# A change to a kernel

A Trainium2 kernel in raw Bass. Each change is traced through the code before it is run; then its result is given, and at the end why.

## The inputs

From the reference program:

~~~python
kernel_name = 'mk_xattn_ffn_d2_seqx_r4_1d6c0f'
~~~

The reference program's inputs, by name, type and shape:

~~~text
x: float32 [16, 128, 256]
ctx_1024: float32 [16, 128, 256]
fside_Bx16xSxS2_0: float32 [16, 16, 128, 128]
fside_SxS2_0: float32 [128, 128]
mask_BxS2_bf0: bool [16, 128]
mask_SxS2_bk0: bool [128, 128]
L0_xattn_Wq: float32 [256, 256]
L0_xattn_bq: float32 [256]
L0_xattn_Wk: float32 [256, 256]
L0_xattn_bk: float32 [256]
L0_xattn_Wv: float32 [256, 256]
L0_xattn_bv: float32 [256]
L0_xattn_Wo: float32 [256, 256]
L0_xattn_bo: float32 [256]
L0_ffn_gate_w: float32 [14, 256]
L0_ffn_w1: float32 [14, 256, 512]
L0_ffn_b1: float32 [14, 512]
L0_ffn_w2: float32 [14, 512, 256]
L0_ffn_b2: float32 [14, 256]
L1_xattn_Wq: float32 [256, 256]
L1_xattn_Wk: float32 [256, 256]
L1_xattn_Wv: float32 [256, 256]
L1_xattn_Wo: float32 [256, 256]
L1_ffn_Wfc_s: float32 [256, 1024]
L1_ffn_bfc_s: float32 [1024]
L1_ffn_Wproj_s: float32 [1024, 256]
L1_ffn_bproj_s: float32 [256]
L1_ffn_Wr: float32 [256, 8]
L1_ffn_Wfc: float32 [8, 256, 1024]
L1_ffn_bfc: float32 [8, 1024]
L1_ffn_Wproj: float32 [8, 1024, 256]
L1_ffn_bproj: float32 [8, 256]
~~~

## The kernel

This version passes the check below. Parts that the changes do not touch are left out, as marked.

~~~python
from contextlib import ExitStack
import concourse.bass as bass
from concourse import mybir
F32 = mybir.dt.float32
I32 = mybir.dt.int32
U32 = mybir.dt.uint32
U8 = mybir.dt.uint8
ALU = mybir.AluOpType
ACT = mybir.ActivationFunctionType
AX = mybir.AxisListType
P = 128
B = 16
D = 256
DC = D // P
H = 16
HD = D // H
HG = 4
NG = H // HG
VW = 2 * HD
BIG = 3.0e38
ROUND = 1.5 * 2.0 ** 23
EPS = 1e-5
TOPK = 2
PIECE = 512
# ... lines 25 to 30 stand in the diff
STORE_ORDER = (0, 1, 10, 2, 11, 3, 4, 12, 5, 13, 6, 7, 14, 8, 9, 15)
def max_slots(experts):
    return (TOPK * B * P + experts * (P - 1)) // P
class Moe:
    def __init__(self, layer, experts, hidden, w1, w2, b2, act):
        self.layer, self.E, self.F, self.w1, self.w2, self.b2, self.act = layer, experts, hidden, w1, w2, b2, act
        self.FC = hidden // P
# ... lines 38 to 40 left out
def build(nc, a, out):
    with ExitStack() as top:
        top.enter_context(nc.allow_non_contiguous_dma(reason="small tables of the router"))
        names, phase_sems = [0], []
        def sem(name):
            names[0] += 1
            phase_sems.append(nc.alloc_semaphore(f"{name}_{names[0]}"))
            return phase_sems[-1]
# ... lines 49 to 59 left out
        c["X"] = sb("X", [P, B, D])
        c["Hn"] = sb("Hn", [P, B, D])
        c["mhalf"] = sb("mhalf", [P, B])
        c["LG1"] = sb("LG1", [P, B, 8])
        c["ident"] = sb("ident", [P, P])
        c["before"] = sb("before", [P, P])
        c["ones"] = sb("ones", [P, P])
        c["vecT1"] = sb("vecT1", [P, 72])
# ... lines 68 to 78 left out
        with ExitStack() as keep:
# ... lines 80 to 101 left out
            shared = shared_weights(nc, alloc(top, "right"), moe1)
            attention1(nc, sem, alloc, a, c, routing, shared, moe1)
# ... lines 104 to 107 left out
        shared_expert(nc, sem, alloc, c, moe1, routing, weights, shared)
        end_phase()
        experts(nc, sem, alloc, c, moe1, routing, weights, shared, out)
        end_phase()
def attention0(nc, sem, alloc, a, c, weights, moe):
    E = moe.E
    with ExitStack() as stack:
        sb = alloc(stack)
        two, groups = range(2), range(NG)
# ... lines 117 to 122 left out
        U = sb("U", [P, H, P])
# ... lines 124 to 148 left out
        bank = [stack.enter_context(nc.psum_tensor(f"attn0_bank{i}", [P, 512], F32)) for i in range(8)]
        S, TE, O, IN, Y = bank[0:4], bank[4], bank[5], bank[6], bank[7]
        K, HT = S[0], S[1]
        w_bank = [TE, S[2], O, O, S[2], S[3], S[2], S[3]]
        table0, table1 = Y, S[0]
# ... lines 154 to 166 left out
        mn_ready, e_ready, et_done, eT_ready, o_done = (
            [sem(f"{name}{g}") for g in groups] for name in ("mn_ready", "e_ready", "et_done", "eT_ready", "o_done"))
# ... lines 169 to 172 left out
        ve_ready, rs_ready, nm_ready, h_ready = sem("ve_ready"), sem("rs_ready"), sem("nm_ready"), sem("h_ready")
# ... lines 174 to 185 left out
        def scores_of(h):
            return S[(h % 8) // 2][:, (2 * (h // 8) + h % 2) * P:(2 * (h // 8) + h % 2 + 1) * P]
        def group_of(b):
            return next(g for g, (first, last) in enumerate(LN_GROUPS) if first <= b < last)
        @block.sync
        def _(sp):
            def load_x(g):
                some = slice(*LN_GROUPS[g])
                sp.dma_start(c["X"][:, some], a["x"].rearrange("b t d -> t b d")[:, some]).then_inc(x_loaded[g], 16)
# ... lines 195 to 209 left out
            def store_h(b):
                sp.wait_ge(h_ready, b + 1)
                sp.dma_start(token_rows(c["hn"], b), c["Hn"][:, b]).then_inc(c["hn_stored"][0], 16)
# ... lines 213 to 227 left out
            for b in range(2, B):
                sp.wait_ge(in_done, b - 1)
                load_ctx(b)
                for half in two:
                    sp.wait_ge(mn_ready[2 * half + 1], b - 1)
# ... lines 233 to 238 left out
            for half in two:
                sp.wait_ge(mn_ready[2 * half + 1], B - 1)
# ... lines 241 to 245 left out
        def _(pool):
# ... lines 247 to 256 left out
                pool.tensor_scalar(xn[b % 2][:], c["X"][:, b], c["rstd"][:, b:b + 1], c["nmr"][:, b:b + 1],
                                   ALU.mult, ALU.add).then_inc(xn_ready, 1)
            def add_bo(b):
# ... lines 260 to 262 left out
                pool.tensor_tensor(c["X"][:, b], c["X"][:, b], c["bo"][:], ALU.add).then_inc(xb_ready, 1)
            def bias(b, half):
# ... lines 265 to 269 left out
            def layer_norm(b):
# ... lines 271 to 277 left out
                pool.tensor_scalar(c["Hn"][:, b], c["X"][:, b], rs[:], nm[:], ALU.mult, ALU.add).then_inc(h_ready, 1)
# ... lines 279 to 318 left out
        def _(pe):
            def turn_w(m):
# ... lines 321 to 323 left out
                elif m in (4, 5):
                    pe.wait_ge(mn_ready[3], B)
# ... lines 326 to 339 left out
            def turn_vec1():
                pe.wait_ge(late_loaded, 16 * 4)
                pe.wait_ge(mn_ready[2], B)
                pe.transpose(table1[:, 0:72], vec1[:], c["ident"][0:72, 0:72]).then_inc(vec1_turned, 1)
# ... lines 344 to 366 left out
            def project_k(b):
                if b == 0:
                    pe.wait_ge(w_ready, 2)
                else:
                    pe.wait_ge(mn_ready[0], b)
                    pe.wait_ge(mn_ready[2], b)
# ... lines 373 to 388 left out
            def scores(b):
# ... lines 390 to 392 left out
                if b >= 1:
                    pe.wait_ge(mn_ready[1], b)
                    pe.wait_ge(mn_ready[3], b)
# ... lines 396 to 403 left out
            def turn_e(b, g):
                pe.wait_ge(e_ready[g], b + 1)
                if g >= 1:
                    pe.wait_ge(eT_ready[g - 1], b + 1)
                elif b >= 1:
                    pe.wait_ge(eT_ready[3], b)
# ... lines 410 to 412 left out
            def outputs(b, g):
# ... lines 414 to 419 left out
                pe.wait_ge(eT_ready[g], b + 1)
# ... lines 421 to 443 left out
            def turn_h(b):
                pe.wait_ge(h_ready, b + 1)
                if has(b + 3):
                    pe.wait_ge(mn_ready[0], b + 4)
                    pe.wait_ge(mn_ready[2], b + 4)
# ... lines 449 to 513 left out
        def _(act):
# ... lines 515 to 526 left out
            def in_out(b):
# ... lines 528 to 530 left out
                act.activation(xcT[b % 2][:].rearrange("p c t -> p (c t)"), IN[:], ACT.Copy).then_inc(xcT_ready, 1)
            def q_out(b):
# ... lines 533 to 537 left out
                for ch in range(DC):
                    last = act.activation(qT[b % 2][:, ch], IN[:, ch * P:(ch + 1) * P], ACT.Identity,
                                          bias=c["bqs"][:, ch:ch + 1], scale=scale)
                last.then_inc(q_ready, 1)
            def exps(b, g):
                act.wait_ge(mn_ready[g], b + 1)
# ... lines 544 to 548 left out
            def et_out(b, g):
# ... lines 550 to 552 left out
                act.activation(ET[:, HG * g:HG * g + HG].rearrange("p h t -> p (h t)"), TE[:], ACT.Copy
                               ).then_inc(eT_ready[g], 1)
# ... lines 555 to 586 left out
        def _(dve):
            def ln_scales(g):
                first, end = LN_GROUPS[g]
# ... lines 590 to 599 left out
                dve.tensor_scalar(c["nmr"][:, first:end], c["MV"][:, first:end, 1], EPS, None, ALU.add).then_inc(var_ready, 1)
            def mask(first, end, step):
# ... lines 602 to 604 left out
                dve.tensor_tensor(amb[:, some], amb[:, some], bcast(amh[:].rearrange("p (o s) -> p o s", o=1), [P, end - first, P]),
                                  ALU.add).then_inc(amb_ready, 1)
            def tables():
                dve.wait_ge(made, 3)
                dve.tensor_reduce(c["side"][:], c["hmask"][:].rearrange("p (r j) -> p j r", j=2), AX.X, ALU.add
# ... lines 610 to 614 left out
            def second_mask():
# ... lines 616 to 619 left out
                dve.tensor_reduce(c["rowany"][:], m1f[:], AX.X, ALU.max)
            def vec1_out():
                dve.wait_ge(vec1_turned, 1)
                dve.tensor_copy(c["vecT1"][:], table1[:, 0:72])
# ... lines 624 to 636 left out
            def v_out(b):
# ... lines 638 to 643 left out
                dve.tensor_tensor(vaug[b % 2][:, :, 0:HD], Y[:, 0:D].rearrange("p (h d) -> p h d", d=HD),
                                  c["bv"][:].rearrange("p (h d) -> p h d", d=HD), ALU.add).then_inc(v_ready, 1)
            def minima(b, g):
# ... lines 647 to 650 left out
                for h in range(HG * g, HG * g + HG):
                    last = dve.tensor_tensor_reduce(U[:, h], scores_of(h), fs[b % 2][:, h],
                                                    -twice, BIG, ALU.add, ALU.min, mn[b % 2][:, h:h + 1])
                last.then_inc(mn_ready[g], 1)
            def et_out(b):
# ... lines 656 to 659 left out
                dve.tensor_copy(ET[:, HG * g:HG * g + HG].rearrange("p h t -> p (h t)"), TE[:]).then_inc(eT_ready[g], 1)
# ... lines 661 to 675 left out
            def turned(b):
# ... lines 677 to 679 left out
                dve.tensor_copy(onT[:].rearrange("p c t -> p (c t)"), Y[:, 0:D]).then_inc(onT_ready, 1)
            def residual(b):
                dve.wait_ge(wo_done, b + 1)
                dve.wait_ge(xb_ready, b + 1)
                dve.tensor_tensor(c["X"][:, b], c["X"][:, b], Y[:, 0:D], ALU.add).then_inc(x_ready, 1)
            def stats(b):
                dve.wait_ge(x_ready, b + 1)
                dve.bn_stats(st[:], c["X"][:, b]).then_inc(st_ready, 1)
                dve.wait_ge(st_ready, b + 1)
                if b >= 2:
                    dve.wait_ge(h_ready, b - 1)
                dve.bn_aggr(mv[b % 2][:], st[:]).then_inc(mv_ready, 1)
            def logits_out(b):
                dve.wait_ge(lg_done, b + 1)
                dve.tensor_copy(LG[:, b], IN[:, 0:E]).then_inc(lg_ready, 1)
# ... lines 695 to 737 left out
def attention1(nc, sem, alloc, a, c, routing, shared, moe):
    E = moe.E
    with ExitStack() as stack:
        sb = alloc(stack)
        two, groups = range(2), range(NG)
# ... lines 743 to 749 left out
        U = sb("U", [P, H, P])
# ... lines 751 to 759 left out
        mv, mva = ([sb(f"{name}{i}", [P, 2]) for i in two] for name in ("mv", "mva"))
        ve, vea = sb("ve", [P, 1]), sb("vea", [P, 1])
        rs, rsa = sb("rs", [P, 1]), sb("rsa", [P, 1])
        nm, nma = sb("nm", [P, 1]), sb("nma", [P, 1])
# ... lines 764 to 769 stand in the diff
        k_loaded, v_loaded = [sem(f"k_loaded{i}") for i in two], [sem(f"v_loaded{i}") for i in two]
        kzero_ready, vones_ready, v_ready = sem("kzero_ready"), sem("vones_ready"), sem("v_ready")
        y_got = [sem(f"y_got{i}") for i in range(4)]
        y1_ready, y12_ready, clip_ready, xadd_ready = sem("y1_ready"), sem("y12_ready"), sem("clip_ready"), sem("xadd_ready")
        sta_ready, mva_ready = sem("sta_ready"), sem("mva_ready")
# ... lines 775 to 780 stand in the diff
        rz_ready, on_ready = sem("rz_ready"), sem("on_ready")
        onT_done, onT_ready, wo_done = sem("onT_done"), sem("onT_ready"), sem("wo_done")
        x_ready, st_ready, mv_ready = sem("x_ready"), sem("st_ready"), sem("mv_ready")
        ve_ready, rs_ready, nm_ready, h_ready = sem("ve_ready"), sem("rs_ready"), sem("nm_ready"), sem("h_ready")
# ... lines 785 to 789 left out
        def scores_of(h):
            return S[(h % 8) // 2][:, (2 * (h // 8) + h % 2) * P:(2 * (h // 8) + h % 2 + 1) * P]
        @block.sync
        def _(sp):
# ... lines 794 to 797 left out
            def store_h(b):
                sp.wait_ge(h_ready, b + 1)
                sp.dma_start(token_rows(c["hn"], b), c["Hn"][:, b]).then_inc(c["hn_stored"][1], 16)
# ... lines 801 to 805 left out
            for b in range(B):
# ... lines 807 to 820 left out
                if b == 3:
                    load_shared(sp, a, shared)
# ... lines 823 to 825 left out
        def _(pool):
            def normed(b):
# ... lines 828 to 836 left out
                pool.tensor_scalar(xn[b % 2][:], c["X"][:, b], rsa[:], nma[:], ALU.mult, ALU.add).then_inc(xn_ready, 1)
            def layer_norm(b):
# ... lines 839 to 845 left out
                pool.tensor_scalar(c["Hn"][:, b], c["X"][:, b], rs[:], nm[:], ALU.mult, ALU.add).then_inc(h_ready, 1)
            def add_moe(b):
# ... lines 848 to 851 left out
                pool.tensor_tensor(c["X"][:, b], c["X"][:, b], y1, ALU.add).then_inc(xadd_ready, 1)
# ... lines 853 to 874 left out
        def _(pe):
            def bring(b):
# ... lines 877 to 881 left out
                for i in range(DC):
                    last = pe.transpose(IN[:, i * P:(i + 1) * P], xn[b % 2][:, i * P:(i + 1) * P], c["ident"][:])
                last.then_inc(in_done, 1)
            def project_q(b):
                pe.wait_ge(xT_ready, b + 1)
                for co in range(DC):
                    for ci in range(DC):
                        last = pe.matmul(IN[:, co * P:(co + 1) * P], wq[:, ci, co * P:(co + 1) * P], xT[b % 2][:, ci],
                                         start=(ci == 0), stop=(ci == DC - 1))
                last.then_inc(q_done, 1)
            def scores(b):
# ... lines 893 to 895 left out
                if b >= 1:
                    for g in groups:
                        pe.wait_ge(mn_ready[g], b)
                for ch in range(DC):
                    for r in range(4):
                        rows = slice(32 * r, 32 * r + 32)
                        last = pe.matmul(S[r][:, ch * 2 * P:(ch + 1) * 2 * P], qT[par][rows, ch],
                                         kside[par][rows, ch].rearrange("p j s -> p (j s)"), start=True, stop=True)
                last.then_inc(s_done, 1)
            def turn_e(b, g):
                pe.wait_ge(e_ready[g], b + 1)
                if g >= 1:
                    pe.wait_ge(eT_ready[g - 1], b + 1)
                elif b >= 1:
                    pe.wait_ge(eT_ready[3], b)
                for j in range(HG):
                    last = pe.transpose(TE[:, j * P:(j + 1) * P], E_[:, HG * g + j], c["ident"][:])
                last.then_inc(et_done[g], 1)
            def outputs(b, g):
# ... lines 915 to 918 left out
                pe.wait_ge(eT_ready[g], b + 1)
# ... lines 920 to 923 left out
            def turn_back(b):
                pe.wait_ge(oT_ready, b + 1)
                for g in groups:
                    last = pe.transpose(O[:, g * P:(g + 1) * P], oT[:, g], c["ident"][:])
                last.then_inc(ob_done, 1)
            def turn_out(b):
# ... lines 930 to 934 left out
                for i in range(DC):
                    last = pe.transpose(Y[:, i * P:(i + 1) * P], on[:, i * P:(i + 1) * P], c["ident"][:])
                last.then_inc(onT_done, 1)
            def project_out(b):
                pe.wait_ge(onT_ready, b + 1)
                for ci in range(DC):
                    last = pe.matmul(Y[:, 0:D], onT[:, ci], wo[:, ci], start=(ci == 0), stop=(ci == DC - 1))
                last.then_inc(wo_done, 1)
            def turn_h(b):
                pe.wait_ge(h_ready, b + 1)
                if has(b + 3):
                    pe.wait_ge(q_ready, b + 4)
                else:
                    pe.wait_ge(hT_ready, b)
# ... lines 949 to 954 stand in the diff
                    pe.wait_ge(x_ready, b + 2)
                else:
                    pe.wait_ge(lg_ready, b)
                for i in range(DC):
                    last = pe.matmul(Y[:, 0:E], hT[:, i], wr[:, i], start=(i == 0), stop=(i == DC - 1))
                last.then_inc(lg_done, 1)
# ... lines 961 to 974 stand in the diff
                    bring(b + 1)
                if has(b - 1):
                    for g in groups:
                        outputs(b - 1, g)
                if has(b):
# ... lines 980 to 989 stand in the diff
        def _(act):
            act.activation(warm[:], c["mhalf"][:, 0:1], ACT.Exp)
            def in_out(b):
                act.wait_ge(in_done, b + 1)
                if b >= 2:
                    act.wait_ge(q_done, b - 1)
                act.activation(xT[b % 2][:].rearrange("p c t -> p (c t)"), IN[:, 0:D], ACT.Copy).then_inc(xT_ready, 1)
            def q_out(b):
# ... lines 998 to 1000 left out
                act.activation(qT[b % 2][:].rearrange("p c t -> p (c t)"), IN[:, 0:D], ACT.Copy, scale=scale
                               ).then_inc(q_ready, 1)
            def exps(b, g):
                act.wait_ge(mn_ready[g], b + 1)
                if b >= 1:
                    act.wait_ge(et_done[g], b)
                for h in range(HG * g, HG * g + HG):
                    last = act.activation(E_[:, h], U[:, h], ACT.Exp, bias=mn[b % 2][:, h:h + 1], scale=-1.0)
                last.then_inc(e_ready[g], 1)
            def et_out(b, g):
# ... lines 1011 to 1013 left out
                act.activation(ET[:, HG * g:HG * g + HG].rearrange("p h t -> p (h t)"), TE[:], ACT.Copy
                               ).then_inc(eT_ready[g], 1)
            def turned(b):
                act.wait_ge(onT_done, b + 1)
                if b >= 1:
                    act.wait_ge(wo_done, b)
                act.activation(onT[:].rearrange("p c t -> p (c t)"), Y[:, 0:D], ACT.Copy).then_inc(onT_ready, 1)
            def h_out(b):
                act.wait_ge(hT_done, b + 1)
# ... lines 1023 to 1028 stand in the diff
                    exps(b - 1, 2)
                if has(b):
                    q_out(b)
                if has(b - 1):
                    et_out(b - 1, 1)
# ... lines 1034 to 1043 stand in the diff
                if has(b + 1):
                    in_out(b + 1)
        @block.vector
        def _(dve):
            def combine(b):
                y1, y2 = y[b % 4][:, 0], y[b % 4][:, 1]
                dve.wait_ge(y_got[b % 4], 16 * (b // 4) + 16)
                dve.scalar_tensor_tensor(y1, y1, routing["w12"][:, b, 0:1], c["Hn"][:, b], ALU.mult, ALU.add
# ... lines 1052 to 1055 left out
            def stats_ahead(b):
                dve.wait_ge(xadd_ready, b + 1)
                dve.bn_stats(sta[:], c["X"][:, b]).then_inc(sta_ready, 1)
# ... lines 1059 to 1062 left out
            def minima(b, g):
# ... lines 1064 to 1066 left out
                for h in range(HG * g, HG * g + HG):
                    last = dve.tensor_tensor_reduce(U[:, h], scores_of(h), c["M1"][:],
                                                    -1.0, BIG, ALU.add, ALU.min, mn[b % 2][:, h:h + 1])
                last.then_inc(mn_ready[g], 1)
            def et_out(b):
# ... lines 1072 to 1075 left out
                dve.tensor_copy(ET[:, HG * g:HG * g + HG].rearrange("p h t -> p (h t)"), TE[:]).then_inc(eT_ready[g], 1)
# ... lines 1077 to 1091 left out
            def residual(b):
                dve.wait_ge(wo_done, b + 1)
                dve.scalar_tensor_tensor(c["X"][:, b], Y[:, 0:D], c["rowany"][:, 0:1], c["X"][:, b], ALU.mult, ALU.add
                                         ).then_inc(x_ready, 1)
            def stats(b):
                dve.wait_ge(x_ready, b + 1)
                dve.bn_stats(st[:], c["X"][:, b]).then_inc(st_ready, 1)
                dve.wait_ge(st_ready, b + 1)
                if b >= 2:
                    dve.wait_ge(h_ready, b - 1)
                dve.bn_aggr(mv[b % 2][:], st[:]).then_inc(mv_ready, 1)
            def logits_out(b):
                dve.wait_ge(lg_done, b + 1)
                dve.tensor_copy(LG[:, b], Y[:, 0:E]).then_inc(lg_ready, 1)
            for b in range(-3, B + 3):
                if has(b - 1):
                    o_out(b - 1)
                if has(b - 3):
# ... lines 1110 to 1115 stand in the diff
                    divide(b - 1)
                if has(b + 2):
                    stats_ahead(b + 2)
                if has(b + 1):
# ... lines 1120 to 1122 left out
                    residual(b - 1)
                if has(b):
                    et_out(b)
                if has(b - 1):
# ... lines 1127 to 1132 stand in the diff
    return not isinstance(b, int) or b >= n
def upto(b, n):
    return not isinstance(b, int) or b <= n
def paired(eng, n, step, first=2):
    turns = (n - first - 2) // 2
    for i in range(first):
        step(i, i % 2, i // 2)
    with eng.Fori(0, turns) as i:
        step(i * 2 + first, 0, i + first // 2)
        step(i * 2 + first + 1, 1, i + first // 2)
    for i in range(first + 2 * turns, n):
# ... lines 1144 to 1151 left out
def shared_weights(nc, keep, moe):
    return {
        "w1": keep("w1_shared", [P, DC, moe.F]),
        "w2": keep("w2_shared", [P, moe.FC, D]),
        "bias": keep("bias_shared", [P, D]),
        "loaded": nc.alloc_semaphore("shared_loaded"),
    }
def load_shared(sp, a, shared):
    sp.dma_start(shared["w1"][:], a["L1_ffn_Wfc_s"].rearrange("(c p) f -> p c f", p=P)).then_inc(shared["loaded"], 16)
    sp.dma_start(shared["w2"][:], a["L1_ffn_Wproj_s"].rearrange("(c p) d -> p c d", p=P)).then_inc(shared["loaded"], 16)
    sp.dma_start(shared["bias"][:], bcast(a["L1_ffn_bproj_s"].rearrange("(o d) -> o d", o=1), [P, D])
                 ).then_inc(shared["loaded"], 16)
def expert_w2(nc, keep, moe):
    return {
        "w2": keep("w2", [P, moe.E * moe.FC * D]),
        "b2": keep("b2", [P, moe.E * D]),
        "rows": keep("rows", [P, 2, D]),
        "rows_loaded": [nc.alloc_semaphore(f"rows_loaded{moe.layer}_{i}") for i in range(2)],
        "loaded": nc.alloc_semaphore(f"weights_loaded{moe.layer}"),
        "b2_loaded": nc.alloc_semaphore(f"b2_loaded{moe.layer}"),
    }
def expert_w1(keep, moe, weights):
    weights["w1"] = keep("w1", [P, moe.E * DC * moe.F])
def load_w2(sp, moe, weights, e):
    sp.dma_start(weights["w2"][:, bass.ds(e * (moe.FC * D), moe.FC * D)].rearrange("p (c d) -> p c d", d=D),
                 moe.w2[e].rearrange("(c p) d -> p c d", p=P)).then_inc(weights["loaded"], 16)
def load_w1(sp, moe, weights, e):
    sp.dma_start(weights["w1"][:, e * DC * moe.F:(e + 1) * DC * moe.F].rearrange("p (c f) -> p c f", c=DC),
                 moe.w1[e].rearrange("(c p) f -> p c f", p=P)).then_inc(weights["loaded"], 16)
# ... lines 1181 to 1183 left out
def route_buffers(sb, moe, weights):
    E, S = moe.E, moe.slots
    spare = weights["rows"][:].rearrange("p i d -> p (i d)") if S * (E - 1) <= 2 * D else sb("cmp", [P, S * (E - 1)])[:]
    return {
        "cmp": spare[:, 0:S * (E - 1)].rearrange("p (s e) -> p s e", s=S),
# ... lines 1189 to 1192 left out
        "nslot": sb("nslot", [P, E]), "first": sb("first", [P, E]), "base": sb("base", [P, E]),
        "pos": sb("pos", [P, B, E]), "rowf": sb("rowf", [P, TOPK, B]),
        "expf": sb("expf", [P, S]),
        "iota_e": sb("iota_e", [P, E]), "iota_b": sb("iota_b", [P, B]), "iota_s": sb("iota_s", [P, S]),
        "iota_p": sb("iota_p", [P, P]), "first_row": sb("first_row", [P, S]), "code": sb("code", [P, TOPK, B]),
        "pad_row": sb("pad_row", [P, S]), "place": sb("place", [P, TOPK, B]), "start": sb("start", [P, TOPK, B]),
        "row": sb("row", [P, S]), "late": sb("late", [P, S]), "pad": sb("pad", [P, S]),
    }
def route_counters(pool, r, iotas_ready):
    E, S = r["iota_e"].shape[1], r["iota_s"].shape[1]
    pool.iota(r["iota_e"][:], [[1, E]], base=0, channel_multiplier=0, allow_small_or_imprecise_dtypes=True)
    pool.iota(r["iota_b"][:], [[P, B]], base=0, channel_multiplier=0, allow_small_or_imprecise_dtypes=True)
    pool.iota(r["iota_s"][:], [[1, S]], base=0, channel_multiplier=0, allow_small_or_imprecise_dtypes=True
              ).then_inc(iotas_ready, 1)
    pool.iota(r["iota_p"][:], [[1, P]], base=0, channel_multiplier=0, allow_small_or_imprecise_dtypes=True)
    pool.iota(r["first_row"][:], [[P, S]], base=0, channel_multiplier=0, allow_small_or_imprecise_dtypes=True)
    pool.iota(r["code"][:], [[B * P, TOPK], [P, B]], base=1, channel_multiplier=1, allow_small_or_imprecise_dtypes=True)
    pool.iota(r["pad_row"][:], [[P, S]], base=TOPK * B * P, channel_multiplier=1, allow_small_or_imprecise_dtypes=True
              ).then_inc(iotas_ready, 1)
def route_ranks(pe, c, moe, r, R, both_ready, ranks_done):
    BE = B * moe.E
# ... lines 1214 to 1217 left out
def route_slots(dve, c, moe, routing, r, R, step, iotas_ready, diff_ready, e2_ready, both_ready, ranks_done, start_ready):
    E, S, BE = moe.E, moe.slots, B * moe.E
    two = range(TOPK)
    LG, w12, full = c[f"LG{moe.layer}"], routing["w12"], [P, B, E]
    top8, ix8, ixf, hot, both, diff, e2, den, tmp = (
        r[k] for k in ("top8", "ix8", "ixf", "hot", "both", "diff", "e2", "den", "tmp"))
    cnt, pre, over, nslot, first, base, pos, rowf, cmp, expf = (
        r[k] for k in ("cnt", "pre", "over", "nslot", "first", "base", "pos", "rowf", "cmp", "expf"))
# ... lines 1226 to 1232 left out
        last = dve.max(top8[:, b], LG[:, b])
# ... lines 1234 to 1236 left out
        last = dve.max_index(ix8[:, b], top8[:, b], LG[:, b])
# ... lines 1238 to 1242 left out
        last = dve.tensor_tensor(hot[j][:], ie, bcast(ixf[:, :, j:j + 1], full), ALU.is_equal)
# ... lines 1244 to 1250 left out
    dve.memset(first[:, 0:1], 0.0)
# ... lines 1252 to 1260 left out
    link(dve.tensor_reduce(nslot[:], over[:], AX.X, ALU.add))
    link(dve.tensor_copy(first[:, 1:E], nslot[:, 0:E - 1]))
    begin, spare, d = first, base, 1
# ... lines 1264 to 1271 left out
    for j in two:
        link(dve.tensor_tensor(tmp[:], pos[:], hot[j][:], ALU.mult))
        link(dve.tensor_reduce(rowf[:, j], tmp[:], AX.X, ALU.add))
# ... lines 1275 to 1278 left out
    link(dve.tensor_tensor(cmp, bcast(iota_s[:].rearrange("p (s o) -> p s o", o=1), [P, S, E - 1]),
                           bcast(begin[:, 1:E].rearrange("p (o e) -> p o e", o=1), [P, S, E - 1]), ALU.is_ge))
    link(dve.tensor_reduce(expf[:], cmp, AX.X, ALU.add))
# ... lines 1282 to 1299 left out
        last = dve.tensor_scalar(to[:, i], r["first_row"][:], r["start"][:, j, b + i:b + i + 1],
                                  r["code"][:, j, b + i:b + i + 1], ALU.is_equal, ALU.mult)
    last.then_inc(slot_ready, 1)
def invert_places(pe, r, n, T, place_ready, slot_ready, inverted):
# ... lines 1304 to 1306 left out
    for i in range(size):
        last = pe.matmul(T, r["is_place"][n % ring][:, i], r["in_slot"][n % ring][:, i],
                         start=(n == 0 and i == 0), stop=(n == TOPK * B // size - 1 and i == size - 1))
    last.then_inc(inverted, 1)
def slot_rows(dve, routing, r, T, inverted, made):
    dve.wait_ge(inverted, len(place_chunks(r)))
    dve.tensor_scalar(r["row"][:], T, 1.0, 0.0, ALU.subtract, ALU.max)
    dve.tensor_scalar(r["late"][:], T, B * P + 0.5, float(B * P), ALU.is_gt, ALU.mult)
    dve.tensor_scalar(r["pad"][:], T, 0.5, None, ALU.is_lt).then_inc(made, 1)
# ... lines 1316 to 1331 left out
def route_and_project(nc, sem, alloc, a, c, moe, routing, weights):
    with ExitStack() as stack:
# ... lines 1334 to 1341 left out
        bank = [stack.enter_context(nc.psum_tensor(f"route{moe.layer}_bank{i}", [P, 512], F32)) for i in range(5)]
        R, C, KV = bank[0], bank[1:3], bank[3:5]
        wk, wv = c["WT"][:, 5], c["WT"][:, 6]
        T = R[:, 2 * B * moe.E:2 * B * moe.E + moe.slots]
# ... lines 1346 to 1389 left out
        def _(pe):
            def turn(b):
# ... lines 1392 to 1394 left out
                for i in range(DC):
                    last = pe.transpose(C[b % 2][:, i * P:(i + 1) * P], ctx_sb[b % 4][:, i * P:(i + 1) * P], c["ident"][:])
# ... lines 1397 to 1411 left out
            for b in range(B):
# ... lines 1413 to 1417 left out
                if 9 <= b < 9 + len(place_chunks(r)) // 2:
                    for n in (2 * (b - 9), 2 * (b - 9) + 1):
                        invert_places(pe, r, n, T, place_ready, slot_ready, inverted)
# ... lines 1421 to 1425 left out
        def _(dve):
            route_slots(dve, c, moe, routing, r, R, step, iotas_ready, diff_ready, e2_ready, both_ready, ranks_done,
                        start_ready)
            for n in range(len(place_chunks(r))):
                mark_places(dve, r, n, start_ready, place_ready, inverted)
# ... lines 1431 to 1437 stand in the diff
        two = range(2)
        xT = [sb(f"xT{i}", [P, DC, P]) for i in two]
        hid = [sb(f"hid{i}", [P, FC, P]) for i in two]
        warm = sb("warm", [P, 1])
# ... lines 1442 to 1446 left out
        bank = [stack.enter_context(nc.psum_tensor(f"shared_bank{i}", [P, 512], F32)) for i in range(8)]
        T, R, HB, Y = bank[0], bank[1], bank[2:6], bank[6:8]
# ... lines 1449 to 1452 left out
        bias_added = sem("bias_added")
        xT_done, xT_ready = sem("xT_done"), sem("xT_ready")
        hid_done, hid_ready = sem("hid_done"), sem("hid_ready")
        y_done, y_added = sem("y_done"), sem("y_added")
# ... lines 1457 to 1464 left out
        def _(pool):
            route_counters(pool, r, iotas_ready)
            pool.wait_ge(shared["loaded"], 16 * 3)
            for b in range(B):
                pool.tensor_tensor(c["X"][:, b], c["X"][:, b], shared["bias"][:], ALU.add).then_inc(bias_added, 1)
            gather_first(pool, c, routing, moe, weights, made)
        @block.tensor
        def _(pe):
            def turn(n):
# ... lines 1474 to 1480 stand in the diff
                for f in range(FC):
                    if FC * n + f >= 4:
                        pe.wait_ge(hid_ready, FC * n + f - 3)
                    for i in range(DC):
                        last = pe.matmul(HB[f % 4][:, 0:P], w1[:, i, f * P:(f + 1) * P], xT[n % 2][:, i],
                                         start=(i == 0), stop=(i == DC - 1))
                    last.then_inc(hid_done, 1)
            def down(n):
                if n >= 2:
                    pe.wait_ge(y_added, n - 1)
                for f in range(FC):
                    pe.wait_ge(hid_ready, FC * n + f + 1)
                    last = pe.matmul(Y[n % 2][:, 0:D], hid[n % 2][:, f], w2[:, f], start=(f == 0), stop=(f == FC - 1))
# ... lines 1494 to 1496 left out
            pe.wait_ge(shared["loaded"], 16 * 3)
            up(0)
            for n in range(N):
                if n + 1 < N:
# ... lines 1501 to 1503 left out
                if n + 2 < N:
# ... lines 1505 to 1510 left out
        def _(act):
            def in_out(n):
                act.wait_ge(xT_done, n + 1)
                if n >= 2:
                    act.wait_ge(hid_done, FC * (n - 1))
                act.activation(xT[n % 2][:].rearrange("p c t -> p (c t)"), T[:, 0:D], ACT.Copy).then_inc(xT_ready, 1)
            def tile(n):
                if n >= 2:
                    act.wait_ge(y_done, n - 1)
                for f in range(FC):
                    act.wait_ge(hid_done, FC * n + f + 1)
                    act.activation(hid[n % 2][:, f], HB[f % 4][:, 0:P], moe.act, bias=c["vecT1"][:, 64 + f:65 + f]
                                   ).then_inc(hid_ready, 1)
# ... lines 1524 to 1529 left out
            for n in range(1, N):
                tile(n)
                if n + 1 < N:
                    in_out(n + 1)
        @block.vector
# ... lines 1535 to 1542 stand in the diff
                if 2 <= n < 10:
                    for i in range(4 * (n - 2), 4 * (n - 1)):
                        mark_places(dve, r, i, start_ready, place_ready, inverted)
                        mark_slots(dve, r, i, slot_ready)
# ... lines 1547 to 1549 left out
def experts(nc, sem, alloc, c, moe, routing, weights, shared=None, out=None):
    FC, E, n_slots = moe.FC, moe.E, moe.slots
    n_all = n_slots if out is None else n_slots + B - SHARED_FIRST
    CF = PIECE // P
    NP = moe.F // PIECE
    with ExitStack() as stack:
# ... lines 1556 to 1560 left out
        if moe.layer == 0:
            hid = [sb(f"hid{i}", [P, FC, P])[:] for i in two]
        else:
            hid = [c["Hn"][:, FC // DC * i:FC // DC * (i + 1)].rearrange("p b (c t) -> p (b c) t", t=P) for i in two]
        warm = sb("warm", [P, 1])
        yb = [sb(f"yb{i}", [P, D]) for i in two]
        bank = [stack.enter_context(nc.psum_tensor(f"experts{moe.layer}_bank{i}", [P, 512], F32)) for i in range(8)]
        T, HB, Y = bank[0:2], bank[2:6], bank[6:8]
# ... lines 1569 to 1572 left out
        hid_ready = sem("hid_ready")
# ... lines 1574 to 1576 left out
        if out is not None:
            yt = [weights["w1"][:, b * TOPK * D:(b + 1) * TOPK * D].rearrange("p (j d) -> p j d", j=TOPK) for b in range(B)]
# ... lines 1579 to 1582 left out
        def tile_of(n):
            return SHARED_FIRST + n - n_slots
        @block.sync
        def _(sp):
            if out is not None:
# ... lines 1588 to 1591 left out
                for b in STORE_ORDER:
# ... lines 1593 to 1596 left out
                    sp.dma_start(out[b], c["X"][:, b]).then_inc(stored, 16)
                sp.wait_ge(stored, 16 * B)
        @block.gpsimd
        def _(pool):
# ... lines 1601 to 1617 left out
            else:
                for b in range(ON_DVE, B):
                    if b >= SHARED_FIRST:
                        pool.wait_ge(y_ready, n_slots + b - SHARED_FIRST + 1)
                    for j in two:
# ... lines 1623 to 1625 left out
                        pool.tensor_tensor(c["X"][:, b], c["X"][:, b], yt[b][:, j], ALU.add
                                           ).then_inc(part_added if j == 1 else part_step, 1)
        @block.tensor
        def _(pe):
            def turn(n, par, k):
# ... lines 1631 to 1633 left out
                for i in range(DC):
                    last = pe.transpose(T[par][:, i * P:(i + 1) * P], rows[par][:, i * P:(i + 1) * P], c["ident"][:])
                last.then_inc(xT_done, 1)
            def turn_tile(n, par):
                pe.wait_ge(xT_ready, n - 1)
                for i in range(DC):
                    last = pe.transpose(T[par][:, i * P:(i + 1) * P], c["Hn"][:, tile_of(n), i * P:(i + 1) * P], c["ident"][:])
                last.then_inc(xT_done, 1)
            def up_tile(n, par):
                pe.wait_ge(xT_ready, n + 1)
                for f in range(FC):
                    pe.wait_ge(hid_ready, FC * n + f - 3)
                    for i in range(DC):
                        last = pe.matmul(HB[f % 4][:, 0:P], shared["w1"][:, i, f * P:(f + 1) * P], xT[par][:, i],
                                         start=(i == 0), stop=(i == DC - 1))
                    last.then_inc(hid_done, 1)
            def down_tile(n, par):
                pe.wait_ge(y_ready, n - 1)
                for f in range(FC):
                    pe.wait_ge(hid_ready, FC * n + f + 1)
                    last = pe.matmul(Y[par][:, 0:D], hid[par][:, f], shared["w2"][:, f], start=(f == 0), stop=(f == FC - 1))
# ... lines 1655 to 1657 left out
            def up(n, par, k):
                pe.wait_ge(xT_ready, n + 1)
                for f in range(FC):
# ... lines 1661 to 1663 left out
                    if after(n, 1) or f >= 4:
                        pe.wait_ge(hid_ready, FC * n + f - 3)
# ... lines 1666 to 1669 left out
            def down(n, par, k):
# ... lines 1671 to 1673 left out
                for f in range(FC):
                    pe.wait_ge(hid_ready, FC * n + f + 1)
                    last = pe.matmul(Y[par][:, 0:D], hid[par][:, f],
                                     weights["w2"][:, bass.ds(e * (FC * D) + f * D, D)],
                                     start=(f == 0), stop=(f == FC - 1))
# ... lines 1679 to 1694 left out
            pe.wait_ge(weights["loaded"], 32 * E)
# ... lines 1696 to 1700 left out
        def _(act):
            act.activation(warm[:], c["mhalf"][:, 0:1], moe.act)
            def slot(n, par, k):
# ... lines 1704 to 1706 left out
                for f in range(FC):
                    if moe.layer == 0:
                        bias = c["vecT0"][:, bass.ds(e * FC + (4 + f), 1)]
                    else:
                        bias = c["vecT1"][:, bass.ds(e * FC + f, 1)]
                    act.wait_ge(hid_done, FC * n + f + 1)
                    act.activation(hid[par][:, f], HB[f % 4][:, 0:P], moe.act, bias=bias).then_inc(hid_ready, 1)
            paired(act, n_slots, slot)
            for n in range(n_slots, n_all):
                act.wait_ge(y_done, n - 1)
                for f in range(FC):
                    act.wait_ge(hid_done, FC * n + f + 1)
                    act.activation(hid[n % 2][:, f], HB[f % 4][:, 0:P], moe.act, bias=c["vecT1"][:, 64 + f:65 + f]
                                   ).then_inc(hid_ready, 1)
# ... lines 1721 to 1727 left out
        def _(dve):
            def in_out(n, par):
                dve.wait_ge(xT_done, n + 1)
                if after(n, 2):
                    dve.wait_ge(hid_done, FC * (n - 1))
                dve.tensor_copy(xT[par][:].rearrange("p c t -> p (c t)"), T[par][:, 0:D]).then_inc(xT_ready, 1)
            def bring_w1(n, par):
                e = dve.value_load(routing["expert"][0:1, at(n)], min_val=0, max_val=E - 1)
                for q in range(NP):
                    if after(n, 2) or NP * n + q >= 2:
                        dve.wait_ge(hid_done, n * FC + CF * (q - 1))
# ... lines 1739 to 1754 left out
            dve.wait_ge(weights["loaded"], 32 * E)
# ... lines 1756 to 1758 left out
            def add_tile(n):
                dve.wait_ge(y_done, n + 1)
                dve.tensor_tensor(c["X"][:, tile_of(n)], c["X"][:, tile_of(n)], Y[n % 2][:, 0:D], ALU.add).then_inc(y_ready, 1)
            def add_routed(b):
                dve.wait_ge(yt_got[b], 16)
                dve.scalar_tensor_tensor(c["X"][:, b], yt[b][:, 0], routing["w12"][:, b, 0:1], c["X"][:, b], ALU.mult, ALU.add
                                         ).then_inc(routed_step, 1)
                dve.wait_ge(routed_step, b + 1)
                dve.scalar_tensor_tensor(c["X"][:, b], yt[b][:, 1], routing["w12"][:, b, 1:2], c["X"][:, b], ALU.mult, ALU.add
                                         ).then_inc(routed_added, 1)
# ... lines 1769 to 1795 left out
~~~

## The check

Each version is built for the chip and then run in the instruction-level simulator with its race detector on. The run must end, and the outputs must be finite and agree with the reference within bounds. A version can fail by a data race, a semaphore race, a deadlock, NaN or inf, wrong values, a read of memory that it has not written, or a refusal by the build. The simulator fills memory that was never written with NaN and refuses most reads of bytes that still belong to an earlier tile. The race detector takes semaphore waits and drains, with what follows from them, as order. Queue order serves between TensorE's matmuls and transposes, except in the row-tile case below; on another engine it does not order a compute instruction's write after an earlier compute instruction's read, whatever the distance. It also counts as data races, when nothing orders them, two engines on one PSUM bank and 32-partition quadrant, reads included; two matmuls from different row tiles of one tiling mode into one bank and quadrant; and two Pool instructions in which different Q7 cores both read or both write the same 16 partitions, the cores being counted from each operand's start partition. A wait on an engine's compute instruction covers its earlier compute instructions. Most reads of SBUF or PSUM bytes last written under another tensor's name are refused, padding included.

## Change 1, to the kernel above

~~~diff
--- before.py
+++ after.py
@@ -25,6 +25,7 @@
 SHARED_FIRST = 14
 CHUNK = 4
 AHEAD = 4
+SHARED_EARLY = 1
 LN_GROUPS = ((0, 1), (1, 4), (4, 8), (8, 12), (12, 16))
 ON_DVE = 10
 LOAD_ORDER = (0, 10, 1, 2, 11, 3, 4, 12, 5, 6, 13, 7, 14, 8, 9, 15)
@@ -764,6 +765,8 @@
         hT = sb("hT", [P, DC, P])
         bank = [stack.enter_context(nc.psum_tensor(f"attn1_bank{i}", [P, 512], F32)) for i in range(8)]
         S, TE, O, IN, Y = bank[0:4], bank[4], bank[5], bank[6], bank[7]
+        FC = moe.FC
+        hx, hid = y[0][:, 0].rearrange("p (c t) -> p c t", c=DC), U[:, 0:FC]
         wq, wo = c["WT"][:, 4], c["WT"][:, 7]
         scale = HD ** -0.5
         LG, wr = c["LG1"], c["gT1"]
@@ -775,6 +778,8 @@
         vea_ready, rsa_ready, nma_ready, xn_ready = sem("vea_ready"), sem("rsa_ready"), sem("nma_ready"), sem("xn_ready")
         in_done, xT_ready, q_done, q_ready = sem("in_done"), sem("xT_ready"), sem("q_done"), sem("q_ready")
         s_done = sem("s_done")
+        hx_done, hx_ready, up_done, hid_ready, down_done = (
+            sem("hx_done"), sem("hx_ready"), sem("up_done"), sem("hid_ready"), sem("down_done"))
         mn_ready, e_ready, et_done, eT_ready, o_done = (
             [sem(f"{name}{g}") for g in groups] for name in ("mn_ready", "e_ready", "et_done", "eT_ready", "o_done"))
         oT_ready, ob_done = sem("oT_ready"), sem("ob_done")
@@ -949,6 +954,32 @@
                 for i in range(DC):
                     last = pe.transpose(IN[:, i * P:(i + 1) * P], c["Hn"][:, b, i * P:(i + 1) * P], c["ident"][:])
                 last.then_inc(hT_done, 1)
+            def turn_shared():
+                pe.wait_ge(h_ready, 1)
+                for i in range(DC):
+                    last = pe.transpose(IN[:, D + i * P:D + (i + 1) * P], c["Hn"][:, 0, i * P:(i + 1) * P], c["ident"][:])
+                last.then_inc(hx_done, 1)
+            def up_shared(first, end):
+                if first == 0:
+                    pe.wait_ge(hx_ready, 1)
+                    pe.wait_ge(shared["loaded"], 16 * 3)
+                    for g in groups:
+                        pe.wait_ge(mn_ready[g], B)
+                for f in range(first, end):
+                    if f >= 4:
+                        pe.wait_ge(hid_ready, f - 3)
+                    for i in range(DC):
+                        last = pe.matmul(S[f % 4][:, 0:P], shared["w1"][:, i, f * P:(f + 1) * P],
+                                         hx[:, i], start=(i == 0), stop=(i == DC - 1))
+                    last.then_inc(up_done, 1)
+            def down_shared(first, end):
+                if first == 0:
+                    pe.wait_ge(eT_ready[3], B)
+                for f in range(first, end):
+                    pe.wait_ge(hid_ready, f + 1)
+                    last = pe.matmul(TE[:, 0:D], hid[:, f], shared["w2"][:, f], start=(f == 0), stop=(f == FC - 1))
+                if end == FC:
+                    last.then_inc(down_done, 1)
             def logits(b):
                 pe.wait_ge(hT_ready, b + 1)
                 if has(b + 1):
@@ -961,14 +992,22 @@
             for b in range(-1, B + 3):
                 if has(b):
                     scores(b)
+                if b == B:
+                    up_shared(0, 2)
+                if b == B + 1:
+                    up_shared(3, 5)
                 if has(b - 2):
                     turn_out(b - 2)
                 if has(b - 3):
                     turn_h(b - 3)
+                if b == B + 2:
+                    down_shared(4, 6)
                 if has(b - 1):
                     turn_e(b - 1, 2)
                 if has(b - 2):
                     project_out(b - 2)
+                if b == B + 1:
+                    up_shared(5, 7)
                 if has(b - 1):
                     turn_e(b - 1, 3)
                 if has(b + 1):
@@ -980,10 +1019,19 @@
                     turn_e(b, 0)
                 if has(b - 3):
                     logits(b - 3)
+                if b == B:
+                    up_shared(2, 3)
+                if b == B + 1:
+                    up_shared(7, FC)
+                    down_shared(0, 4)
+                if b == B + 2:
+                    down_shared(6, FC)
                 if has(b + 1):
                     project_q(b + 1)
                 if has(b):
                     turn_e(b, 1)
+                if b == B - 1:
+                    turn_shared()
                 if has(b - 1):
                     turn_back(b - 1)
         @block.scalar
@@ -1023,6 +1071,11 @@
                 if b >= 1:
                     act.wait_ge(lg_done, b)
                 act.activation(hT[:].rearrange("p c t -> p (c t)"), IN[:, 0:D], ACT.Copy).then_inc(hT_ready, 1)
+            def gelu(first, end):
+                for f in range(first, end):
+                    act.wait_ge(up_done, f + 1)
+                    act.activation(hid[:, f], S[f % 4][:, 0:P], moe.act,
+                                   bias=c["vecT1"][:, 64 + f:65 + f]).then_inc(hid_ready, 1)
             for b in range(-1, B + 3):
                 if has(b - 1):
                     et_out(b - 1, 0)
@@ -1034,10 +1087,16 @@
                     exps(b - 1, 3)
                 if has(b - 2):
                     turned(b - 2)
+                if b == B + 1:
+                    gelu(3, 5)
                 if has(b - 3):
                     h_out(b - 3)
+                if b == B + 1:
+                    gelu(5, FC)
                 if has(b - 1):
                     et_out(b - 1, 2)
+                if b == B:
+                    gelu(0, 3)
                 if has(b):
                     exps(b, 0)
                     exps(b, 1)
@@ -1110,6 +1169,9 @@
                     logits_out(b - 3)
                 if has(b):
                     minima(b, 3)
+                if b == B - 1:
+                    dve.wait_ge(hx_done, 1)
+                    dve.tensor_copy(hx.rearrange("p c t -> p (c t)"), IN[:, D:2 * D]).then_inc(hx_ready, 1)
                 if has(b + 3):
                     combine(b + 3)
                 if has(b - 1):
@@ -1127,6 +1189,8 @@
                     stats(b - 1)
                 if has(b + 1):
                     minima(b + 1, 2)
+            dve.wait_ge(down_done, 1)
+            dve.tensor_tensor(c["X"][:, 0], c["X"][:, 0], TE[:, 0:D], ALU.add)
 def at(b):
     return slice(b, b + 1) if isinstance(b, int) else bass.ds(b, 1)
 def after(b, n):
@@ -1431,7 +1495,7 @@
                 mark_slots(dve, r, n, slot_ready)
             slot_rows(dve, routing, r, T, inverted, made)
 def shared_expert(nc, sem, alloc, c, moe, routing, weights, shared):
-    FC, N = moe.FC, SHARED_FIRST
+    FC, N, S0 = moe.FC, SHARED_FIRST - SHARED_EARLY, SHARED_EARLY
     w1, w2 = shared["w1"], shared["w2"]
     with ExitStack() as stack:
         sb = alloc(stack)
@@ -1474,7 +1538,7 @@
                 if n >= 1:
                     pe.wait_ge(xT_ready, n)
                 for i in range(DC):
-                    last = pe.transpose(T[:, i * P:(i + 1) * P], c["Hn"][:, n, i * P:(i + 1) * P], c["ident"][:])
+                    last = pe.transpose(T[:, i * P:(i + 1) * P], c["Hn"][:, S0 + n, i * P:(i + 1) * P], c["ident"][:])
                 last.then_inc(xT_done, 1)
             def up(n):
                 pe.wait_ge(xT_ready, n + 1)
@@ -1535,8 +1599,8 @@
         def _(dve):
             def add_shared(n):
                 dve.wait_ge(y_done, n + 1)
-                dve.wait_ge(bias_added, n + 1)
-                dve.tensor_tensor(c["X"][:, n], c["X"][:, n], Y[n % 2][:, 0:D], ALU.add).then_inc(y_added, 1)
+                dve.wait_ge(bias_added, S0 + n + 1)
+                dve.tensor_tensor(c["X"][:, S0 + n], c["X"][:, S0 + n], Y[n % 2][:, 0:D], ALU.add).then_inc(y_added, 1)
             route_slots(dve, c, moe, routing, r, R, step, iotas_ready, diff_ready, e2_ready, both_ready, ranks_done,
                         start_ready)
             for n in range(N):
~~~

### Trace

1. Hunks in order.
 - The constant `SHARED_EARLY = 1`.
 - Aliases `hx` (over `y[0][:, 0]`) and `hid` (over `U[:, 0:FC]`).
 - Five semaphores: `hx_done`, `hx_ready`, `up_done`, `hid_ready`, `down_done`.
 - PE functions: `turn_shared` (IN columns D to 2D), `up_shared` (banks S[0..3]), `down_shared` (TE).
 - PE call sites at b = 15 to 18.
 - ACT `gelu`, reading S and writing U, with call sites at b = 16 and 17.
 - DVE copy IN to `hx` at b = 15, and a final add of TE into `X[:, 0]`.
 - `shared_expert`: N becomes 13, with Hn, X and `bias_added` indices shifted by S0 = 1.

2. Sizes. `vecT1` has 72 columns and the shared bias starts at 64, so FC = 8. `hid` is then U heads 0..7 and `hx` is [P, 2, P] over 256 columns. The up calls cover (0,2), (2,3), (3,5), (5,7), (7,8): each f once, in order. The gelu calls cover (0,3), (3,5), (5,8). The down calls cover (0,4), (4,6), (6,8). Nothing is skipped.

3. Does `turn_shared` meet another engine in bank IN? It runs on PE at b = 15, after `turn_e(15, 1)`. Earlier readers of IN are ACT's `q_out(15)` and `h_out(12)`. `turn_h(12)` has `pe.wait_ge(q_ready, b + 4)`, that is 16, which covers `q_out(15)`. `logits(12)` has `pe.wait_ge(hT_ready, b + 1)`, that is 13, which covers `h_out(12)`. Both precede `turn_shared` on PE. `bring(16)` and `project_q(16)` do not exist. Its source `Hn[:, 0]` is covered by `pe.wait_ge(h_ready, 1)`.

4. Does the DVE read of IN collide with the next PE write there? That write is `turn_h(13)` at b = 16. In that trip `up_shared(0, 2)` comes first, and with first == 0 it executes `pe.wait_ge(hx_ready, 1)`. The DVE read is therefore over. ACT's next read, `h_out(13)`, waits on `hT_done` from `turn_h(13)`. IN is clean.

5. Can the DVE wait on `hx_done` close a cycle? DVE in trip 15 has issued `o_out(14)`, `logits_out(12)` and `minima(15, 3)`. To reach `turn_shared`, PE needs `turn_e(15, 0)`, `logits(12)` and `turn_e(15, 1)`.
 - `turn_e(15, 0)` needs `eT_ready[3]` = 15; DVE's `et_out` for tile 14 belongs to trip 14, ACT's printed calls being groups 0 to 2.
 - `logits(12)` needs `x_ready` = 14, from `residual(13)` in DVE trip 14.
 - `turn_e(15, 1)` needs `eT_ready[0]` = 16 from ACT's `et_out(15, 0)`, the first item of ACT trip 16, and `e_ready[1]` = 16 from `exps(15, 1)` in trip 15.
 - ACT trip 15 needs `turn_out(13)`, `turn_h(12)` and `turn_e(14, 2)`, all earlier in PE trip 15.
 None of these needs a DVE item after the copy.

6. Are the bytes of `y[0][:, 0]` free? They last served tile 12, since 16 is beyond the last tile. Pool's `add_moe(12)` reads `y1` and increments `xadd_ready`; DVE waits for 13 in `stats_ahead(12)`, trip 10. The copy is in trip 15. DVE's own combine accesses precede Pool's add through the chain; the waits inside `add_moe` and the tail of `combine` are left out. PE reads `hx` after `hx_ready`, so it is written under that same name first.

7. S banks. Their readers are DVE's `minima`, and `up_shared(0, …)` waits `mn_ready[g]` at B for every group, which also lies after the row-tiled scores matmuls. For reuse: f = 4 into S[0] waits `hid_ready` 1, and f = 7 into S[3] waits 4, so the earlier gelu read has ended each time. While gelu reads S[0], PE writes other banks.

8. U as `hid`. ACT's `exps(15, 0)` and `exps(15, 1)` read heads 0..7, and ACT's `gelu` later writes them. ACT queue order does not serve for a write after a read. Is there a semaphore path? `exps` increments `e_ready[0]` and `e_ready[1]`; PE waits 16 on each in `turn_e(15, 0)` and `turn_e(15, 1)`, trip 15, before `up_shared` in trip 16; its matmuls increment `up_done`, and gelu waits `up_done`. The path exists for all eight heads. `exps(15, 2)` and `exps(15, 3)` read heads 8..15, disjoint. DVE's writes of U are covered by `mn_ready`.

9. Progress of trips 16 to 18.
 - ACT trip 16 reaches `gelu(0, 3)` after `et_out(15, 2)`, and it needs `up_done` 3. PE gives that after `turn_e(15, 3)`, `outputs(15, g)` and `logits(13)`. Those need `eT_ready[2]` from ACT before gelu, `eT_ready[3]` from DVE trip 15, and `hT_ready` 14 from `h_out(13)`, also before gelu.
 - PE trip 17: `up_shared(3, 5)` needs at most `hid_ready` 1, from `gelu(0, 3)`. ACT's `gelu(3, 5)` then follows `turned(15)`, whose transpose comes next on PE. `up_shared(5, 7)` needs 2 and 3, already given. `logits(14)` needs `h_out(14)`, which sits after `gelu(3, 5)`; its `up_done` 5 is already issued. `up_shared(7, 8)` needs 4, from `gelu(3, 5)`. `down_shared(0, 4)` needs up to 4.
 - PE trip 18 needs 5..8 from `gelu(5, FC)`, which needs `up_done` 8. No cycle.

10. TE. `down_shared(0, 4)` waits `eT_ready[3]` at 16. That value follows `turn_e(15, 3)`, which waited `eT_ready[2]`, so ACT's and DVE's reads are over. The group starts at f = 0 and stops at f = 7; between its pieces PE writes IN and Y only. The Trainium skill's PSUM page makes a cleared zero region one bank, so the TE sum survives.

11. Final DVE add. It waits `down_done` 1 and takes one PSUM tensor input, which is legal. Prior readers of `X[:, 0]`: Pool's `layer_norm(0)`, covered by DVE's `dve.wait_ge(h_ready, b - 1)` at `stats(2)`; and DVE's `bn_stats`, covered by `st_ready`. It carries no increment. The following phase's Pool bias add depends on the phase boundary, whose lines are left out; both the Block exit and `end_phase()` stand between.

12. `shared_expert`. `turn(n)` reads Hn tiles 1..13, `add_shared(n)` updates X tiles 1..13, and `bias_added` is waited at n + 2, up to 14 of 16. Pool still adds the bias to all 16 tiles, including tile 0. `mark_places` uses n from 2 to 9, inside 13. PE's placement loop is partly left out. `experts` still owns tiles 14 and 15, so each tile gets the shared expert once. `shared["loaded"]` is waited at 48 here as well, and it is not among the phase semaphores.

13. Weighing. No fault was met. The riskiest new access is the gelu write over U on the engine that read it; it closes through `e_ready`, PE and `act.wait_ge(up_done, f + 1)`. The IN overlap closes at `pe.wait_ge(hx_ready, 1)`. What remains is the unseen phase boundary and the hidden loop lines of `shared_expert`. The forecast is a pass.

Verdict before the run: it passes the check (chance of passing: 86 in 100).

### Result

The version passed the check. It also gave the right result on a Trainium2 chip.

## Why change 1 passed

A near version failed with a data race:

~~~text
PsumBankConflict: PSUM bank conflict (core 0): PE WRITE(attn1_bank2) and the earlier Activation READ(attn1_bank2) both use PSUM bank 2, partitions 0-31, and nothing orders them: the earlier instruction is Activation instruction #965 and engine PE is only synchronized with Activation instructions through #963.
Prior Instruction I-8910 : ACT Activation wait:S[up_done_309]>=2 out=[dt.float32@U_258_set+128:[[2048, 128], [1, 128]]] in=[dt.float32@attn1_bank2_set+128:[[512, 128], [1, 128]], dt.float32@vecT1_8_set+65:[[72, 128], [1, 1]], 1, 0] func=ActivationFunctionType.Gelu_apprx_tanh  update:S[hid_ready_310]++1
[cut]
~~~

From that version to this one:

~~~diff
--- before.py
+++ after.py
@@ -964,9 +964,11 @@
                     pe.wait_ge(hx_ready, 1)
                     pe.wait_ge(shared["loaded"], 16 * 3)
-                    pe.wait_ge(mn_ready[1], B)
-                    pe.wait_ge(mn_ready[3], B)
+                    for g in groups:
+                        pe.wait_ge(mn_ready[g], B)
                 for f in range(first, end):
+                    if f >= 4:
+                        pe.wait_ge(hid_ready, f - 3)
                     for i in range(DC):
-                        last = pe.matmul(S[2 + f // 4][:, f % 4 * P:(f % 4 + 1) * P], shared["w1"][:, i, f * P:(f + 1) * P],
+                        last = pe.matmul(S[f % 4][:, 0:P], shared["w1"][:, i, f * P:(f + 1) * P],
                                          hx[:, i], start=(i == 0), stop=(i == DC - 1))
                     last.then_inc(up_done, 1)
@@ -1073,5 +1075,5 @@
                 for f in range(first, end):
                     act.wait_ge(up_done, f + 1)
-                    act.activation(hid[:, f], S[2 + f // 4][:, f % 4 * P:(f % 4 + 1) * P], moe.act,
+                    act.activation(hid[:, f], S[f % 4][:, 0:P], moe.act,
                                    bias=c["vecT1"][:, 64 + f:65 + f]).then_inc(hid_ready, 1)
             for b in range(-1, B + 3):
~~~

The easiest break was the bank shared by the new up-projection on PE and `gelu` on ACT. The deciding rule is in the message and on the PSUM page of the Trainium skill: two engines must not use one bank and quadrant unordered, even at different columns.

In the near version `S[2 + f // 4][:, f % 4 * P:(f % 4 + 1) * P]` put f = 0 to 3 side by side in S[2], and PE had no wait on `hid_ready` in `up_shared`. The message names an ACT Gelu waiting `up_done` >= 2, so f = 1, reading `attn1_bank2`, and a PE write to that bank. PE was synchronized with ACT only through #963, while the read is #965. The PE instruction is not named; likely it is the matmul for f = 2 or 3.

Here `S[f % 4][:, 0:P]` gives four consecutive f four different banks. Reuse comes at f + 4, where `pe.wait_ge(hid_ready, f - 3)` requires the GELU of f - 4 to have finished: f = 4 waits 1, f = 7 waits 4.

Since S[0] and S[1] are now written too, `for g in groups: pe.wait_ge(mn_ready[g], B)` covers groups 0 and 2, whose scores lie there. The old waits covered groups 1 and 3, which lie in S[2] and S[3].

The trace in hindsight. The forecast was right. Step 7 decided it: the `hid_ready` and `mn_ready` waits close the bank reuse, the very place where the near version failed. One false statement: step 9 says trip 18 "needs 5..8 from `gelu(5, FC)`". `hid_ready` 5 comes from f = 4 in `gelu(3, 5)`; `gelu(5, FC)` gives 6 to 8. The absence of a cycle stands, as both calls come before. Step 11 rested on left-out lines: the `end_phase()` after `attention1` is not printed. Step 6 left the inside of `add_moe` and the tail of `combine` open, and step 12 part of the PE loop. The pass settles these doubts for the check; the correct chip output is a separate result.

To carry over. When a matmul loop feeds another engine through PSUM, check each pending read against the next matmul by bank, not column: give neighbours different banks and make the reuse wait for the reader's own completion.
